# A change to a kernel

A Trainium2 kernel in Tile for eight cores. Each change is traced through the code before it is run; then its result is given, and at the end why.

## The inputs

From the reference program:

~~~python
kernel_name = 'mk_seq_postln_d1_jaxref_r8_846206'
~~~

The reference program's inputs, by name, type and shape, before any split over the cores:

~~~text
L0_attn_X: bfloat16 [2, 1024, 256]
L0_attn_ln_g: bfloat16 [256]
L0_attn_ln_b: bfloat16 [256]
L0_attn_Wq: bfloat16 [256, 256]
L0_attn_bq: bfloat16 [256]
L0_attn_Wk: bfloat16 [256, 256]
L0_attn_bk: bfloat16 [256]
L0_attn_Wv: bfloat16 [256, 256]
L0_attn_bv: bfloat16 [256]
L0_attn_Wo: bfloat16 [256, 256]
L0_attn_bo: bfloat16 [256]
L0_ffn_U: bfloat16 [8, 256, 64]
L0_ffn_V: bfloat16 [8, 64, 256]
L0_ffn_W1: bfloat16 [256, 256]
L0_ffn_b1: bfloat16 [256]
L0_ffn_W2: bfloat16 [256, 8]
L0_ffn_b2: bfloat16 [8]
~~~

## The kernel

This version passes the check below.

~~~python
import concourse.bass as bass
import concourse.tile as tile
from concourse import mybir
F32 = mybir.dt.float32
BF16 = mybir.dt.bfloat16
I32 = mybir.dt.int32
ALU = mybir.AluOpType
ACTF = mybir.ActivationFunctionType
AX = mybir.AxisListType
SHIFT = 28.0
NEG = -1.0e30
def input_shard_spec():
    return {"L0_attn_X": ("core_a", None, None)}
def kernel(tc, ins, outs):
    nc = tc.nc
    X = ins["L0_attn_X"]
    out = outs[0]
    with tc.sbuf_pool(name="cst", bufs=1) as cst, tc.sbuf_pool(name="wk", bufs=2) as wk, \
            tc.sbuf_pool(name="pp", bufs=4) as pp, \
            tc.psum_pool(name="ps_s", bufs=2) as ps_s, tc.psum_pool(name="ps_m", bufs=2) as ps_m, \
            tc.psum_pool(name="ps_a", bufs=2) as ps_a, \
            tc.manual_schedule(engines={mybir.EngineType.PE, mybir.EngineType.Pool}):
        def T(shape, dt, name):
            return cst.tile(shape, dt, name=name)
        x2 = X[0, :, :]
        xT = [T([128, 2, 512], BF16, "xT%d" % n) for n in range(2)]
        xr = [T([128, 4, 256], BF16, "xr%d" % n) for n in range(2)]
        xo = T([128, 2, 1, 256], BF16, "xo")
        wq = T([128, 2, 256], BF16, "wq")
        wkk = T([128, 2, 256], BF16, "wkk")
        wv = T([128, 2, 256], BF16, "wv")
        wo = T([128, 2, 256], BF16, "wo")
        w1 = T([128, 2, 256], BF16, "w1")
        w2 = T([128, 2, 8], BF16, "w2")
        u_sb = T([128, 2, 8, 64], BF16, "u_sb")
        vT = T([128, 2, 512], BF16, "vT")
        g = T([128, 2], BF16, "g")
        b = T([128, 2], BF16, "b")
        bq = T([128, 2], BF16, "bq")
        bv = T([128, 2], BF16, "bv")
        b1 = T([128, 2], BF16, "b1")
        bo = T([1, 256], BF16, "bo")
        b2 = T([1, 8], BF16, "b2")
        def wap(n):
            return ins[n].rearrange("(t p) e -> p t e", p=128)
        def vap(n):
            return ins[n].rearrange("(t p) -> p t", p=128)
        def xr_load(n):
            nc.scalar.dma_start(out=xr[n][:], in_=x2[512 * n:512 * (n + 1), :].rearrange("(t p) d -> p t d", p=128))
        nc.gpsimd.dma_start(out=g[:], in_=vap("L0_attn_ln_g"))
        xr_load(0)
        nc.sync.dma_start(out=wkk[:], in_=wap("L0_attn_Wk"))
        nc.sync.dma_start_transpose(out=xT[0][:], in_=x2[0:512, :])
        nc.scalar.dma_start(out=wq[:], in_=wap("L0_attn_Wq"))
        nc.scalar.dma_start(out=wv[:], in_=wap("L0_attn_Wv"))
        nc.scalar.preload_act_table_set("natural_log_exp_and_others")
        onesb = T([128, 128], BF16, "onesb")
        ident = T([128, 128], BF16, "ident")
        cen = T([128, 2, 128], BF16, "cen")
        negt = T([128, 132], BF16, "negt")
        Lw = T([128, 132], BF16, "Lw")
        L = T([128, 128], BF16, "L")
        pidx = T([128, 1], I32, "pidx")
        m_eo = T([128, 2], F32, "m_eo")
        eps = T([128, 1], F32, "eps")
        ones48 = T([128, 48], BF16, "ones48")
        vp = T([128, 8, 8, 48], BF16, "vp")
        gf = T([128, 2], F32, "gf")
        gd = T([128, 2], BF16, "gd")
        gq = T([128, 2, 256], BF16, "gq")
        gv = T([128, 2, 256], BF16, "gv")
        nc.vector.memset(onesb[:], 1.0)
        nc.vector.memset(cen[:, 1, :], -1.0 / 256)
        nc.vector.memset(eps[:], 1e-5)
        nc.vector.memset(ones48[:], 1.0)
        nc.vector.memset(ones48[:, 16:32], 0.0)
        nc.gpsimd.iota(pidx[:], pattern=[[0, 1]], base=0, channel_multiplier=1)
        nc.gpsimd.affine_select(out=ident[:], in_=onesb[:], pattern=[[-1, 128]], compare_op=ALU.is_equal,
                                fill=0.0, base=0, channel_multiplier=1)
        nc.gpsimd.dma_start(out=b[:], in_=vap("L0_attn_ln_b"))
        nc.gpsimd.dma_start(out=bq[:], in_=vap("L0_attn_bq"))
        nc.gpsimd.tensor_scalar(out=cen[:, 0, :], in0=ident[:], scalar1=-1.0 / 256, scalar2=None, op0=ALU.add)
        nc.gpsimd.memset(negt[:], NEG)
        for r in range(4):
            nc.gpsimd.affine_select(out=Lw[32 * r:32 * r + 32, :], in_=negt[32 * r:32 * r + 32, :], pattern=[[1, 132]],
                                    compare_op=ALU.is_gt, fill=0.0, base=-3, channel_multiplier=-4)
        nc.gpsimd.memset(vp[:, 0:4, :, 16:32], 0.0)
        nc.gpsimd.dma_start(out=bv[:], in_=vap("L0_attn_bv"))
        nc.gpsimd.dma_start(out=b1[:], in_=vap("L0_ffn_b1"))
        nc.gpsimd.memset(vp[:, 4:8, :, 16:32], 0.0)
        nc.gpsimd.dma_start(out=bo[:], in_=ins["L0_attn_bo"][:].unsqueeze(0))
        nc.gpsimd.dma_start(out=w2[:], in_=wap("L0_ffn_W2"))
        nc.gpsimd.dma_start(out=b2[:], in_=ins["L0_ffn_b2"][:].unsqueeze(0))
        b1f = T([128, 2], F32, "b1f")
        nc.gpsimd.tensor_copy(out=b1f[:], in_=b1[:])
        xr_load(1)
        nc.sync.dma_start_transpose(out=xT[1][:], in_=x2[512:1024, :])
        nc.sync.dma_start(out=wo[:], in_=wap("L0_attn_Wo"))
        pid_sp = nc.sync.partition_id()
        c_sp = pid_sp % 4
        nc.sync.dma_start(
            out=xo[:],
            in_=x2.rearrange("(h p c) d -> p h c d", h=2, c=4)[:, :, bass.ds(c_sp, 1), :],
        )
        for t in range(2):
            nc.sync.dma_start(out=u_sb[:, t, :, :], in_=ins["L0_ffn_U"].rearrange("k (t p) r -> t p k r", p=128)[t])
        nc.sync.dma_start(out=w1[:], in_=wap("L0_ffn_W1"))
        nc.sync.dma_start_transpose(out=vT[:], in_=ins["L0_ffn_V"].rearrange("k r d -> (k r) d"))
        st = T([128, 8, 6], F32, "st")
        mv = T([128, 8, 2], F32, "mv")
        rk = T([128, 8], F32, "rk")
        rhi = T([128, 8], BF16, "rhi")
        rlo = T([128, 8], BF16, "rlo")
        lnv = T([128, 8], F32, "lnv")
        def stats_dve(ts):
            for t in ts:
                nc.vector.bn_stats(out=st[:, t, :], in_=xr[t // 4][:, t % 4, :])
            for t in ts:
                nc.vector.bn_aggr(out=mv[:, t, :], in_=st[:, t, :])
        def stats_act(n):
            s = slice(4 * n, 4 * n + 4)
            nc.scalar.activation(out=lnv[:, s], in_=mv[:, s, 1], func=ACTF.Ln, bias=eps[:, 0:1])
            nc.scalar.activation(out=rk[:, s], in_=lnv[:, s], func=ACTF.Exp, scale=-0.5)
        def split(n):
            s = slice(4 * n, 4 * n + 4)
            nc.vector.tensor_copy(out=rhi[:, s], in_=rk[:, s])
            nc.vector.tensor_tensor(out=rlo[:, s], in0=rk[:, s], in1=rhi[:, s], op=ALU.subtract)
        def stile():
            return ps_s.tile([128, 2, 512], F32, name="s")
        def mtile(shape, dt=F32):
            return ps_m.tile(shape, dt, name="m")
        def atile():
            return ps_a.tile([128, 512], F32, name="acc")
        ck = T([128, 2, 256], BF16, "ck")
        cq = T([128, 2, 256], BF16, "cq")
        cv = T([128, 2, 256], BF16, "cv")
        kT = T([128, 2, 1024], BF16, "kT")
        qm = T([128, 2, 2, 256], BF16, "qm")
        cqv = T([128, 2], F32, "cqv")
        pbv = T([128, 2], F32, "pbv")
        cvb = T([128, 2], BF16, "cvb")
        def rB(n, p):
            for i in range(2):
                for t in range(4):
                    nc.tensor.matmul(p[:, 128 * t:128 * (t + 1)],
                                     lhsT=(rhi, rlo)[i][:, 4 * n + t:4 * n + t + 1].broadcast_to([128, 128]), rhs=ident[:],
                                     start=i == 0 and t == 0, stop=i == 1, skip_group_check=True)
        def kmm(n, T_, dst):
            for kt in range(2):
                nc.tensor.matmul(dst, lhsT=ck[:, kt, 128 * T_:128 * (T_ + 1)], rhs=xT[n][:, kt, :], start=kt == 0, stop=kt == 1)
        def qmm(h, T_, dst):
            for kt in range(2):
                nc.tensor.matmul(dst, lhsT=cq[:, kt, 128 * T_:128 * (T_ + 1)],
                                 rhs=xT[h][:, kt, :].rearrange("p (i c) -> p c i", c=4)[:, bass.ds(c_pe, 1), :],
                                 start=kt == 0, stop=kt == 1)
        def vmm(t, dst):
            for kt in range(2):
                nc.tensor.matmul(dst, lhsT=xT[t // 4][:, kt, 128 * (t % 4):128 * (t % 4 + 1)], rhs=cv[:, kt, :],
                                 start=kt == 0, stop=kt == 1)
        def vevac(t, src, eng):
            dst = vp[:, t, :, :].rearrange("p a (e x) -> p a e x", x=16)[:, :, 0:3:2, :]
            src = src.rearrange("p (a e d) -> p a e d", e=2, d=16)
            if eng is nc.scalar:
                nc.scalar.mul(out=dst, in_=src, mul=rk[:, t:t + 1])
            else:
                eng.tensor_scalar(out=dst, in0=src, scalar1=rk[:, t:t + 1], scalar2=None, op0=ALU.mult)
        def qevac(h, q, rbs):
            qt = wk.tile([128, 2, 128], F32, name="qt")
            qb = wk.tile([128, 2, 128], BF16, name="qb")
            rown = rbs.rearrange("p (i c) -> p c i", c=4)[:, bass.ds(c_dve, 1), :]
            nc.vector.tensor_tensor(out=qt[:], in0=q, in1=rown.broadcast_to([128, 2, 128]), op=ALU.mult)
            nc.vector.tensor_scalar(out=qb[:, 0, :], in0=qt[:, 0, :], scalar1=cqv[:, 0:1], scalar2=None, op0=ALU.add)
            if True:
                nc.vector.tensor_scalar(out=qb[:, 1, :], in0=qt[:, 1, :], scalar1=cqv[:, 1:2], scalar2=None, op0=ALU.add)
            for e in range(2):
                nc.vector.tensor_scalar(out=qm[:, :, e, 128 * h:128 * (h + 1)], in0=qb[:], scalar1=m_eo[:, e:e + 1],
                                        scalar2=None, op0=ALU.mult)
        def dummy(dst, n, width=512):
            for _ in range(n):
                nc.tensor.matmul(dst[:, 0:width], lhsT=onesb[:], rhs=onesb[:, 0:1].broadcast_to([128, width]), start=True, stop=True)
        with tc.manual_schedule(engines={mybir.EngineType.DVE, mybir.EngineType.Activation}):
            sA, sB = stile(), stile()
            dummy(sA[:, 1, :], 10)
            pid_pe = nc.tensor.partition_id()
            c_pe = pid_pe % 4
            pid_dve = nc.vector.partition_id()
            c_dve = pid_dve % 4
            nc.vector.tensor_scalar(out=pidx[:], in0=pidx[:], scalar1=16, scalar2=None, op0=ALU.bitwise_and)
            nc.vector.tensor_scalar(out=m_eo[:, 0:1], in0=pidx[:], scalar1=0.0, scalar2=None, op0=ALU.is_equal)
            nc.vector.tensor_scalar(out=m_eo[:, 1:2], in0=pidx[:], scalar1=0.0, scalar2=None, op0=ALU.is_gt)
            nc.vector.tensor_copy(out=gf[:], in_=g[:])
            nc.vector.tensor_scalar(out=gd[:], in0=g[:], scalar1=1.0 / 256, scalar2=None, op0=ALU.mult)
            pc_k = atile()
            for kt in range(2):
                nc.tensor.matmul(pc_k[:, 0:256], lhsT=gd[:, kt:kt + 1].broadcast_to([128, 128]), rhs=wkk[:, kt, :],
                                 start=kt == 0, stop=kt == 1)
            dummy(sA[:, 1, :], 3)
            stats_dve(range(4))
            stats_act(0)
            def gam(dst, src):
                for t in range(2):
                    nc.vector.tensor_scalar(out=dst[:, t, :], in0=src[:, t, :], scalar1=gf[:, t:t + 1], scalar2=None, op0=ALU.mult)
            def center(dst, src, ps):
                pc = ps.rearrange("p (m e) -> p m e", m=2)
                for mt in range(2):
                    for kt in range(2):
                        nc.tensor.matmul(pc[:, mt, :], lhsT=cen[:, 0 if mt == kt else 1, :], rhs=src[:, kt, :],
                                         start=kt == 0, stop=kt == 1)
                nc.scalar.copy(out=dst[:], in_=pc)
            gam(gq, wq)
            for t in range(2):
                nc.vector.scalar_tensor_tensor(out=ck[:, t, :], in0=wkk[:, t, :], scalar=gf[:, t:t + 1], in1=pc_k[:, 0:256],
                                               op0=ALU.mult, op1=ALU.subtract)
            center(cq, gq, sA[:, 0, :])
            split(0)
            gam(gv, wv)
            kmm(0, 0, sB[:, 0, :])
            rb0, rbs0 = atile(), T([128, 512], F32, "rbs0")
            rB(0, rb0)
            nc.scalar.copy(out=rbs0[:], in_=rb0[:])
            pcv = mtile([128, 512])
            center(cv, gv, pcv[:])
            pb = mtile([128, 4])
            for i, w in enumerate((wq, wv)):
                for T_ in range(2):
                    for kt in range(2):
                        nc.tensor.matmul(pb[:, 2 * i + T_:2 * i + T_ + 1], lhsT=w[:, kt, 128 * T_:128 * (T_ + 1)], rhs=b[:, kt:kt + 1],
                                         start=kt == 0, stop=kt == 1)
            pq0 = atile()
            pq0v = pq0[:, 0:256].rearrange("p (t i) -> p t i", t=2)
            for T_ in range(2):
                qmm(0, T_, pq0v[:, T_:T_ + 1, :])
            nc.vector.tensor_copy(out=L[:].unsqueeze(1), in_=Lw[:, bass.ds(3 - c_dve, 128)].unsqueeze(1))
            nc.vector.tensor_tensor(out=cqv[:], in0=pb[:, 0:2], in1=bq[:], op=ALU.add)
            nc.vector.tensor_copy(out=pbv[:], in_=pb[:, 2:4])
            nc.vector.tensor_tensor(out=kT[:, 0, 0:512], in0=sB[:, 0, :], in1=rbs0[:], op=ALU.mult)
            qevac(0, pq0v, rbs0[:])
            pv = [mtile([128, 2, 256]), None]
            for j in range(2):
                vmm(j, pv[0][:, j, :])
            kt1 = mtile([128, 512])
            kmm(0, 1, kt1[:])
            pv[1] = atile()[:].rearrange("p (a b) -> p a b", a=2)
            for j in range(2):
                vmm(2 + j, pv[1][:, j, :])
            for t in range(2):
                vevac(t, pv[0][:, t, :], nc.scalar)
            for t in range(2):
                vevac(2 + t, pv[1][:, t, :], nc.vector)
            nc.vector.tensor_tensor(out=kT[:, 1, 0:512], in0=kt1[:], in1=rbs0[:], op=ALU.mult)
            stats_dve(range(4, 8))
        uT = T([128, 4, 256], BF16, "uT")
        rbs1 = T([128, 512], F32, "rbs1")
        pq1 = []
        def f_qmm1():
            pq1.append(mtile([128, 2, 128]))
            for T_ in range(2):
                qmm(1, T_, pq1[0][:, T_:T_ + 1, :])
        def f_rb1():
            stats_act(1)
            split(1)
            nc.vector.tensor_tensor(out=cvb[:], in0=pbv[:], in1=bv[:], op=ALU.add)
            p = mtile([128, 512])
            rB(1, p)
            nc.vector.tensor_copy(out=rbs1[:], in_=p[:])
            qevac(1, pq1[0][:], rbs1[:])
        def f_k1(T_):
            def f():
                pk = mtile([128, 512])
                kmm(1, T_, pk[:])
                nc.vector.tensor_tensor(out=kT[:, T_, 512:1024], in0=pk[:], in1=rbs1[:], op=ALU.mult)
            return f
        def f_v1(tt):
            def f():
                pv = mtile([128, 2, 256])
                for j in range(2):
                    vmm(2 * tt + j, pv[:, j, :])
                for j in range(2):
                    vevac(2 * tt + j, pv[:, j, :], nc.vector)
            return f
        def f_u(jj):
            def f():
                pu = mtile([128, 2, 256], BF16)
                for j in range(2):
                    for dt in range(2):
                        nc.tensor.transpose(pu[:, j, 128 * dt:128 * (dt + 1)],
                                            u_sb[:, dt, 4 * jj + 2 * j:4 * jj + 2 * j + 2, :].rearrange("p k r -> p (k r)"), ident[:])
                nc.vector.tensor_copy(out=uT[:, 2 * jj:2 * jj + 2, :], in_=pu[:])
            return f
        yo = [T([128, 256], BF16, "y0"), T([128, 256], BF16, "y1")]
        avs = [T([128, 2, 128], BF16, "av%d" % h) for h in range(2)]
        recs = [T([128, 2, 128], F32, "rec%d" % h) for h in range(2)]
        pairs = []
        order = [(0, T_, e, 0) for T_ in range(2) for e in range(2)]
        order += [(1, T_, e, c) for c in range(2) for T_ in range(2) for e in range(2)]
        for h, T_, e, c in order:
            segs, off = [], 0
            for t in range(4 * c, 4 * c + 4):
                c0 = 32 * (t - 4 * h) if t // 4 == h else 0
                segs.append((t, c0, 128 - c0, off))
                off += 128 - c0
            pairs.append((h, T_, e, segs, off, e == 0 and c == 0, e == 1 and c == h))
        S_t, P_t, acc_t = {}, {}, {}
        def emit_S(k, rp):
            h, T_, e, segs, width, first, last = pairs[k]
            if rp == 0:
                P_t[k] = pp.tile([128, 4, 512], BF16, name="P")
            S = stile()
            if k > 0 and rp == 0:
                dummy(S[:, 0, :], 1, 256 if width == 512 else 160)
            for (t, c0, w, off) in segs:
                diag = t // 4 == h
                for rr in range(2):
                    r = 2 * rp + rr
                    nc.tensor.matmul(S[:, rr, off:off + w], lhsT=kT[32 * r:32 * r + 32, T_, 128 * t:128 * (t + 1)],
                                     rhs=qm[32 * r:32 * r + 32, T_, e, 128 * h + c0:128 * h + c0 + w],
                                     start=True, stop=not diag, skip_group_check=True)
                if diag:
                    for rr in range(2):
                        r = 2 * rp + rr
                        nc.tensor.matmul(S[:, rr, off:off + 32], lhsT=L[32 * r:32 * r + 32, :],
                                         rhs=ident[32 * r:32 * r + 32, 32 * r:32 * r + 32], start=False, stop=True,
                                         skip_group_check=True)
            nc.scalar.activation(out=P_t[k][:, 2 * rp:2 * rp + 2, 0:width], in_=S[:, :, 0:width], func=ACTF.Exp,
                                 scale=0.25, bias=-SHIFT)
        def emit_PV(k):
            h, T_, e, segs, width, first, last = pairs[k]
            if first:
                acc_t[h, T_] = atile()
            acc = acc_t[h, T_]
            P = P_t[k]
            for (t, c0, w, off) in segs:
                for o in range(2):
                    for r in range(4):
                        lhsT = vp[:, t, 4 * T_ + r, 16 * e:16 * e + 32] if o == 0 else ones48[:, 16 * e:16 * e + 32]
                        nc.tensor.matmul(acc[32 * r:32 * r + 32, 128 * o + c0:128 * o + c0 + w], lhsT=lhsT, rhs=P[:, r, off:off + w],
                                         start=first and t == 0 and o == 0, stop=True, skip_group_check=True,
                                         tile_position=(0, 32 * r))
        def fin(h, T_):
            def f():
                acc = acc_t[h, T_]
                nc.vector.reciprocal(out=recs[h][:, T_, :], in_=acc[:, 128:256])
                nc.vector.tensor_tensor(out=avs[h][:, T_, :], in0=acc[:, 0:128], in1=recs[h][:, T_, :], op=ALU.mult)
            return f
        def ln(src, dst, nm, bias):
            s6 = wk.tile([128, 6], F32, name=nm + "s")
            m2 = wk.tile([128, 2], F32, name=nm + "m")
            l = wk.tile([128, 1], F32, name=nm + "l")
            r = wk.tile([128, 1], F32, name=nm + "r")
            nc.vector.bn_stats(out=s6[:], in_=src)
            nc.vector.bn_aggr(out=m2[:], in_=s6[:])
            nc.scalar.activation(out=l[:], in_=m2[:, 1:2], func=ACTF.Ln, bias=bias)
            nc.scalar.activation(out=r[:], in_=l[:], func=ACTF.Exp, scale=-0.5)
            nc.vector.tensor_scalar(out=dst, in0=src, scalar1=m2[:, 0:1], scalar2=r[:, 0:1],
                                    op0=ALU.subtract, op1=ALU.mult)
        def tail(h):
            def pm(big=False):
                if h == 1 and big:
                    return stile()[:, 0, :]
                return mtile([128, 512])[:]
            po = pm(True)[:, 0:256]
            x1 = wk.tile([128, 256], BF16, name="x1")
            x1T = wk.tile([128, 2, 128], BF16, name="x1T")
            hT = wk.tile([128, 2, 128], BF16, name="hT")
            nm = wk.tile([128, 1], F32, name="nm")
            ex = wk.tile([128, 8], BF16, name="ex")
            es = wk.tile([128, 1], F32, name="es")
            ee = wk.tile([128, 1], F32, name="ee")
            x1e = wk.tile([128, 256], BF16, name="x1e")
            vxs = wk.tile([128, 512], F32, name="vxs")
            vx = wk.tile([128, 4, 128], BF16, name="vx")
            def s0():
                nc.tensor.matmul(po, lhsT=ident[:], rhs=xo[:, h, 0, :], start=True, stop=False)
                for T_ in range(2):
                    nc.tensor.matmul(po, lhsT=cvb[:, T_:T_ + 1].broadcast_to([128, 128]), rhs=wo[:, T_, :], start=False, stop=False)
                nc.tensor.matmul(po, lhsT=onesb[0:1, :], rhs=bo[:], start=False, stop=False)
            def s1():
                for T_ in range(2):
                    nc.tensor.matmul(po, lhsT=avs[h][:, T_, :], rhs=wo[:, T_, :], start=False, stop=T_ == 1)
                ln(po, x1[:], "l1", eps[:, 0:1])
            def s2():
                pt = mtile([128, 2, 128], BF16)
                for dt in range(2):
                    nc.tensor.transpose(pt[:, dt, :], x1[:, 128 * dt:128 * (dt + 1)], ident[:])
                nc.vector.tensor_copy(out=x1T[:], in_=pt[:])
            def s3():
                ph = [pm(True)[:, 0:128], pm()[:, 0:128]]
                for mt in range(2):
                    for kt in range(2):
                        nc.tensor.matmul(ph[mt], lhsT=w1[:, kt, 128 * mt:128 * (mt + 1)], rhs=x1T[:, kt, :],
                                         start=kt == 0, stop=kt == 1)
                    if h == 1 and mt == 1:
                        nc.scalar.activation(out=hT[:, mt, :], in_=ph[mt], func=ACTF.Relu, bias=b1f[:, mt:mt + 1])
                    else:
                        nc.vector.tensor_scalar(out=hT[:, mt, :], in0=ph[mt], scalar1=b1f[:, mt:mt + 1], scalar2=0.0,
                                                op0=ALU.add, op1=ALU.max)
            def s4():
                pl = mtile([128, 8])
                nc.tensor.matmul(pl[:], lhsT=onesb[0:1, :], rhs=b2[:], start=True, stop=False)
                for mt in range(2):
                    nc.tensor.matmul(pl[:], lhsT=hT[:, mt, :], rhs=w2[:, mt, :], start=False, stop=mt == 1)
                pvx = pm(True)
                for j in range(4):
                    for kt in range(2):
                        nc.tensor.matmul(pvx[:, 128 * j:128 * (j + 1)], lhsT=vT[:, kt, 128 * j:128 * (j + 1)], rhs=x1T[:, kt, :],
                                         start=kt == 0, stop=kt == 1)
                nc.vector.tensor_reduce(out=nm[:], in_=pl[:], axis=AX.X, op=ALU.max, negate=True)
                nc.scalar.activation(out=ex[:], in_=pl[:], func=ACTF.Exp, bias=nm[:])
                if h == 0:
                    nc.vector.tensor_copy(out=vxs[:], in_=pvx)
                else:
                    nc.scalar.copy(out=vxs[:], in_=pvx)
                nc.vector.tensor_reduce(out=es[:], in_=ex[:], axis=AX.X, op=ALU.add)
                nc.vector.tensor_scalar(out=x1e[:], in0=x1[:], scalar1=es[:], scalar2=None, op0=ALU.mult)
                nc.vector.scalar_tensor_tensor(out=ee[:], in0=es[:], scalar=1e-5, in1=es[:], op0=ALU.mult, op1=ALU.mult)
            peb = []
            def s5():
                p = mtile([128, 512])
                peb.append(p)
                for k in range(8):
                    nc.tensor.matmul(p[64 * (k % 2):64 * (k % 2) + 64, 128 * (k // 2):128 * (k // 2 + 1)],
                                     lhsT=ex[:, k:k + 1].broadcast_to([128, 64]),
                                     rhs=ident[:], start=True, stop=True, skip_group_check=True)
                for jj in range(2):
                    nc.vector.tensor_tensor(out=vx[:, 2 * jj:2 * jj + 2, :].rearrange("p a b -> p (a b)"),
                                            in0=p[:, 256 * jj:256 * (jj + 1)], in1=vxs[:, 256 * jj:256 * (jj + 1)], op=ALU.mult)
            def s6():
                pf = pm(True)[:, 0:256]
                nc.tensor.matmul(pf, lhsT=ident[:], rhs=x1e[:], start=True, stop=False)
                for j in range(4):
                    nc.tensor.matmul(pf, lhsT=vx[:, j, :], rhs=uT[:, j, :], start=False, stop=j == 3)
                ln(pf, yo[h][:], "l2", ee[:, 0:1])
            return [s0, s1, s2, s3, s4, s5, s6]
        tails = {}
        def start_tail(h, n):
            def f():
                tails[h] = tail(h)
                for i in range(n):
                    tails[h][i]()
            return f
        def st_(h, i):
            return lambda: tails[h][i]()
        def f_dummy(n, width=512):
            def f():
                d = mtile([128, 512])
                dummy(d, n, width)
            return f
        fillA = {}
        fillB = {0: [f_qmm1], 1: [f_rb1], 3: [fin(0, 0)], 4: [f_k1(0)], 5: [f_v1(2), fin(0, 1)], 6: [f_v1(3), start_tail(0, 2)],
                 7: [f_k1(1), f_u(0)], 8: [f_u(1), st_(0, 2)], 9: [fin(1, 0), st_(0, 3)], 10: [st_(0, 4)], 11: [fin(1, 1), st_(0, 5)]}
        N = len(pairs)
        emit_S(0, 0)
        emit_S(0, 1)
        for k in range(N):
            if k + 1 < N:
                emit_S(k + 1, 0)
            for f in fillA.get(k, []):
                f()
            if k + 1 < N:
                emit_S(k + 1, 1)
            if k == N - 1:
                start_tail(1, 1)()
            emit_PV(k)
            for f in fillB.get(k, []):
                f()
        tails[0][6]()
        tails[1][1]()
        for i in range(2, 7):
            tails[1][i]()
        ev = [T([128, 8, 256], BF16, "ev0"), T([128, 8, 256], BF16, "ev1")]
        with tc.collective(replica_groups=[list(range(8))], shared_outs=[ev[0][:], ev[1][:]], sems=2) as cc:
            for h in range(2):
                inc = cc.remote_dma_broadcast_einops(ev[h][:], yo[h][:], remote_sem=cc.sems[h], repeat="R p f -> S p R f")
                cc.wait_inc(cc.sems[h], inc, acquire=[ev[h][:]])
        for h in range(2):
            dst = out.rearrange("b (h p c) d -> h p b (c d)", h=2, p=128, c=4)[h]
            (nc.sync if h == 0 else nc.scalar).dma_start(out=dst, in_=ev[h][:].rearrange("p (b c) d -> p b (c d)", b=2))
~~~

## The check

Each version is built for the chip and then run in the instruction-level simulator with its race detector on. The run must end, and the outputs must be finite and agree with the reference within bounds. A version can fail by a data race, a semaphore race, a deadlock, NaN or inf, wrong values, a read of memory that it has not written, or a refusal by the build. The simulator fills memory that was never written with NaN and refuses most reads of bytes that still belong to an earlier tile. Tile gives a tile its slot at its first write; tiles of one tag take their slots in the order in which the code first writes them, while other ready work may be reordered; a deadlock over slots is found when the kernel is built. The race detector takes semaphore waits and drains, with what follows from them, as order. Queue order serves between TensorE's matmuls and transposes, except in the row-tile case below; on another engine it does not order a compute instruction's write after an earlier compute instruction's read, whatever the distance. It also counts as data races, when nothing orders them, two engines on one PSUM bank and 32-partition quadrant, reads included; two matmuls from different row tiles of one tiling mode into one bank and quadrant; and two Pool instructions in which different Q7 cores both read or both write the same 16 partitions, the cores being counted from each operand's start partition. A wait on an engine's compute instruction covers its earlier compute instructions. Most reads of SBUF or PSUM bytes last written under another tensor's name are refused, padding included.

## Change 1, to the kernel above

~~~diff
--- before.py
+++ after.py
@@ -8,7 +8,10 @@
 ACTF = mybir.ActivationFunctionType
 AX = mybir.AxisListType
 SHIFT = 28.0
+FB_ENGINES = (mybir.EngineType.PE, mybir.EngineType.DVE, mybir.EngineType.Activation)
 NEG = -1.0e30
+SUM_MIN, SUM_MAX = 1.0e-30, 1.0e30
+ALL_OK = 0x47000000
 def input_shard_spec():
     return {"L0_attn_X": ("core_a", None, None)}
 def kernel(tc, ins, outs):
@@ -19,7 +22,7 @@
             tc.sbuf_pool(name="pp", bufs=4) as pp, \
             tc.psum_pool(name="ps_s", bufs=2) as ps_s, tc.psum_pool(name="ps_m", bufs=2) as ps_m, \
             tc.psum_pool(name="ps_a", bufs=2) as ps_a, \
-            tc.manual_schedule(engines={mybir.EngineType.PE, mybir.EngineType.Pool}):
+            tc.manual_schedule(engines={mybir.EngineType.PE, mybir.EngineType.Pool, mybir.EngineType.DVE, mybir.EngineType.Activation}):
         def T(shape, dt, name):
             return cst.tile(shape, dt, name=name)
         x2 = X[0, :, :]
@@ -178,7 +181,7 @@
         def dummy(dst, n, width=512):
             for _ in range(n):
                 nc.tensor.matmul(dst[:, 0:width], lhsT=onesb[:], rhs=onesb[:, 0:1].broadcast_to([128, width]), start=True, stop=True)
-        with tc.manual_schedule(engines={mybir.EngineType.DVE, mybir.EngineType.Activation}):
+        if True:
             sA, sB = stile(), stile()
             dummy(sA[:, 1, :], 10)
             pid_pe = nc.tensor.partition_id()
@@ -308,6 +311,8 @@
             S = stile()
             if k > 0 and rp == 0:
                 dummy(S[:, 0, :], 1, 256 if width == 512 else 160)
+                if k in (3, 4):
+                    dummy(S[:, 0, :], 2)
             for (t, c0, w, off) in segs:
                 diag = t // 4 == h
                 for rr in range(2):
@@ -353,7 +358,8 @@
             nc.scalar.activation(out=r[:], in_=l[:], func=ACTF.Exp, scale=-0.5)
             nc.vector.tensor_scalar(out=dst, in0=src, scalar1=m2[:, 0:1], scalar2=r[:, 0:1],
                                     op0=ALU.subtract, op1=ALU.mult)
-        def tail(h):
+        shares = {}
+        def tail(h, share=None):
             def pm(big=False):
                 if h == 1 and big:
                     return stile()[:, 0, :]
@@ -365,10 +371,12 @@
             nm = wk.tile([128, 1], F32, name="nm")
             ex = wk.tile([128, 8], BF16, name="ex")
             es = wk.tile([128, 1], F32, name="es")
-            ee = wk.tile([128, 1], F32, name="ee")
-            x1e = wk.tile([128, 256], BF16, name="x1e")
             vxs = wk.tile([128, 512], F32, name="vxs")
-            vx = wk.tile([128, 4, 128], BF16, name="vx")
+            if share is None:
+                share = (wk.tile([128, 1], F32, name="ee"), wk.tile([128, 256], BF16, name="x1e"),
+                         wk.tile([128, 4, 128], BF16, name="vx"))
+            ee, x1e, vx = share
+            shares[h] = share
             def s0():
                 nc.tensor.matmul(po, lhsT=ident[:], rhs=xo[:, h, 0, :], start=True, stop=False)
                 for T_ in range(2):
@@ -431,6 +439,70 @@
                     nc.tensor.matmul(pf, lhsT=vx[:, j, :], rhs=uT[:, j, :], start=False, stop=j == 3)
                 ln(pf, yo[h][:], "l2", ee[:, 0:1])
             return [s0, s1, s2, s3, s4, s5, s6]
+        ok = [T([128, 2, 128], BF16, "ok%d" % h) for h in range(2)]
+        okn = [T([1, 1], F32, "okn%d" % h) for h in range(2)]
+        flag = {}
+        def guard(h, T_):
+            def f():
+                a = wk.tile([128, 128], F32, name="ga")
+                c = wk.tile([128, 128], F32, name="gc")
+                rec = recs[h][:, T_, :]
+                nc.gpsimd.tensor_scalar(out=a[:], in0=rec, scalar1=1.0 / SUM_MAX, scalar2=None, op0=ALU.is_ge)
+                nc.gpsimd.tensor_scalar(out=c[:], in0=rec, scalar1=1.0 / SUM_MIN, scalar2=None, op0=ALU.is_le)
+                nc.gpsimd.tensor_tensor(out=ok[h][:, T_, :], in0=a[:], in1=c[:], op=ALU.mult)
+            return f
+        def guard_sum(h):
+            def f():
+                p = mtile([1, 256])
+                nc.tensor.matmul(p[:], lhsT=onesb[:, 0:1], rhs=ok[h][:].rearrange("p a b -> p (a b)"), start=True, stop=True)
+                nc.vector.tensor_reduce(out=okn[h][:], in_=p[:], axis=AX.X, op=ALU.add)
+                flag[h] = nc.values_load(okn[h][:].bitcast(I32), engines=FB_ENGINES, min_val=0, max_val=ALL_OK,
+                                         skip_runtime_bounds_check_because="the count of a 0/1 tile lies in its bounds")
+            return f
+        def exact(h):
+            zr = wk.tile([128, 256], BF16, name="zr")
+            mk = wk.tile([128, 4, 128], BF16, name="mk")
+            nc.vector.memset(zr[:, 0:128], 1.0)
+            nc.vector.memset(zr[:, 128:256], 0.0)
+            for t in range(4):
+                p = mtile([128, 512])
+                nc.tensor.matmul(p[:, 0:128], lhsT=ident[32 * t:32 * t + 32, :], rhs=L[32 * t:32 * t + 32, :], start=True, stop=False)
+                nc.tensor.matmul(p[:, 0:128], lhsT=zr[32 * t:32 * t + 1, 128 - 32 * t:256 - 32 * t], rhs=negt[32 * t:32 * t + 1, 0:128],
+                                 start=False, stop=True)
+                nc.vector.tensor_copy(out=mk[:, t, :], in_=p[:, 0:128])
+            acc = atile()
+            for T_ in range(2):
+                for r in range(4):
+                    R = slice(32 * r, 32 * r + 32)
+                    for e in range(2):
+                        S = stile() if h else mtile([128, 1, 512])
+                        for c in range(h + 1):
+                            nc.tensor.matmul(S[:, c, :], lhsT=qm[R, T_, e, 128 * h:128 * h + 128], rhs=kT[R, T_, 512 * c:512 * c + 512],
+                                             start=True, stop=c < h)
+                        nc.tensor.matmul(S[:, h, :], lhsT=ident[:], rhs=mk[:].rearrange("p a b -> p (a b)"), start=False, stop=True)
+                        nm = wk.tile([128, 1], F32, name="xnm")
+                        sm = wk.tile([128, 1], F32, name="xsm")
+                        P = pp.tile([128, 4, 512], BF16, name="P")
+                        nc.vector.tensor_reduce(out=nm[:], in_=S[:, 0:h + 1, :].rearrange("p a b -> p (a b)"), axis=AX.X, op=ALU.max,
+                                                negate=True)
+                        nc.vector.tensor_scalar(out=nm[:], in0=nm[:], scalar1=0.25, scalar2=None, op0=ALU.mult)
+                        for c in range(h + 1):
+                            nc.scalar.activation(out=P[:, c, :], in_=S[:, c, :], func=ACTF.Exp, scale=0.25, bias=nm[:])
+                        Pf = P[:, 0:h + 1, :].rearrange("p a b -> p (a b)")
+                        nc.vector.tensor_reduce(out=sm[:], in_=Pf, axis=AX.X, op=ALU.add)
+                        nc.vector.reciprocal(out=sm[:], in_=sm[:])
+                        nc.vector.tensor_scalar(out=Pf, in0=Pf, scalar1=sm[:], scalar2=None, op0=ALU.mult)
+                        for c in range(h + 1):
+                            pt = mtile([128, 4, 128], BF16)
+                            PT = wk.tile([128, 4, 128], BF16, name="PT")
+                            for j in range(4):
+                                nc.tensor.transpose(pt[:, j, :], P[:, c, 128 * j:128 * (j + 1)], ident[:])
+                            nc.vector.tensor_copy(out=PT[:], in_=pt[:])
+                            for j in range(4):
+                                nc.tensor.matmul(acc[R, 0:128], lhsT=vp[:, 4 * c + j, 4 * T_ + r, 16 * e:16 * e + 32], rhs=PT[:, j, :],
+                                                 start=e == 0 and c == 0 and j == 0, stop=e == 1 and c == h and j == 3,
+                                                 skip_group_check=True, tile_position=(0, 32 * r))
+                nc.vector.tensor_copy(out=avs[h][:, T_, :], in_=acc[:, 0:128])
         tails = {}
         def start_tail(h, n):
             def f():
@@ -445,28 +517,37 @@
                 d = mtile([128, 512])
                 dummy(d, n, width)
             return f
-        fillA = {}
-        fillB = {0: [f_qmm1], 1: [f_rb1], 3: [fin(0, 0)], 4: [f_k1(0)], 5: [f_v1(2), fin(0, 1)], 6: [f_v1(3), start_tail(0, 2)],
-                 7: [f_k1(1), f_u(0)], 8: [f_u(1), st_(0, 2)], 9: [fin(1, 0), st_(0, 3)], 10: [st_(0, 4)], 11: [fin(1, 1), st_(0, 5)]}
+        def fallback(h, n):
+            with tc.If(flag[h] < ALL_OK, preferred_fallthrough_block=False):
+                exact(h)
+                ts = tail(h, shares[h])
+                for i in range(n):
+                    ts[i]()
+        fill = {0: [f_qmm1], 2: [f_rb1], 3: [f_k1(0), fin(0, 0), guard(0, 0)], 4: [f_k1(1), fin(0, 1), guard(0, 1)],
+                5: [start_tail(0, 2), guard_sum(0)], 6: [f_v1(2), st_(0, 2)], 7: [f_v1(3), st_(0, 3)],
+                8: [f_u(0), f_u(1), st_(0, 4)], 9: [fin(1, 0), guard(1, 0), st_(0, 5)], 10: [st_(0, 6)],
+                11: [fin(1, 1), guard(1, 1)]}
         N = len(pairs)
         emit_S(0, 0)
         emit_S(0, 1)
         for k in range(N):
             if k + 1 < N:
                 emit_S(k + 1, 0)
-            for f in fillA.get(k, []):
-                f()
-            if k + 1 < N:
                 emit_S(k + 1, 1)
-            if k == N - 1:
+            else:
+                fallback(0, 7)
                 start_tail(1, 1)()
             emit_PV(k)
-            for f in fillB.get(k, []):
+            for f in fill.get(k, []):
                 f()
-        tails[0][6]()
         tails[1][1]()
-        for i in range(2, 7):
-            tails[1][i]()
+        tails[1][2]()
+        tails[1][3]()
+        guard_sum(1)()
+        tails[1][4]()
+        tails[1][5]()
+        fallback(1, 6)
+        tails[1][6]()
         ev = [T([128, 8, 256], BF16, "ev0"), T([128, 8, 256], BF16, "ev1")]
         with tc.collective(replica_groups=[list(range(8))], shared_outs=[ev[0][:], ev[1][:]], sems=2) as cc:
             for h in range(2):
~~~

### Trace

1. Hunks in order.
 - Constants: `FB_ENGINES`, `SUM_MIN`, `SUM_MAX`, `ALL_OK`.
 - Outer `manual_schedule` gains DVE and Activation; the inner one becomes `if True:`.
 - `emit_S`: two more dummies into `S[:, 0, :]` at k = 3 and 4.
 - `tail`: `ee`, `x1e`, `vx` may come from `share`.
 - New `ok`, `okn`, `guard`, `guard_sum`, `exact`, with tags `ga gc zr mk xnm xsm PT` in wk and shared tags `m`, `s`, `acc`, `P`.
 - `fallback` under `tc.If`; `fill` replaces `fillA`/`fillB`; both halves of `emit_S(k+1)` come first; the final order changes.

2. `ALL_OK`. Does the pattern equal the count? `ok[h]` is [128, 2, 128], so 32768 ones when all pass, which is 2^15. Biased exponent 142 = 0x8E, shifted by 23 gives 0x47000000. Column sums of 128 over 256 columns are exact in fp32. Positive floats order as integers, so `flag[h] < ALL_OK` holds only if a sum left its range.

3. Is the branch taken on the drawn data? `rec` is 1/sum, with sum built from exp(0.25·s − 28). The range 1e-30 to 1e30 allows 0.25·s from about −41 to +97. The row sums of the drawn data likely stay inside, and a single-key row at s = 0 sums to about 7e-13. Every lane has a sum: `ones48[:, 16e:16e+32]` gives ones to 16 rows for e = 0 and to the other 16 for e = 1. The count then likely reaches 32768, so the bodies are built but skipped.

4. With four engines in emission order, does any read precede its write?
 - `qm` columns 128:256 come from `f_rb1` at fill 2; `emit_S(4)` is emitted in trip k = 3.
 - `kT[:, 0, 512:]` at fill 3 and `kT[:, 1, 512:]` at fill 4; the first c = 1 pair is k = 8, emitted in trip 7.
 - `vp` t = 4, 5 at fill 6 and t = 6, 7 at fill 7; `emit_PV(8)` follows.
 - `uT` at fill 8, read by `s6` at fill 10. `cvb` at fill 2, read by `s0` at fill 5.
 - `avs[0]` from `fin` at fills 3 and 4, read by `s1` at fill 5.
 - `fin(1, 0)` at fill 9 follows `emit_PV(9)`, the last pair of (1, 0); `fin(1, 1)` follows `emit_PV(11)`.
 Each write is emitted first.

5. Could in-order streams block over slots of tag `m` (two)? In setup: `pcv` is copied inside `center`; `pb` is read by `cqv` and `pbv` before `kt1`; `pv[0]` takes the `pcv` slot. `pq1` is live from fill 0 to fill 2, where `p` makes two; nothing else of this tag is written at fill 1. In `s4` of h = 0, `pl` and `pvx` make two, and both have their readers before `s5`. `guard_sum(0)` comes after `ln(po, ...)`. Two is never exceeded.

6. Tag `acc` (two slots). (0,0) opens at PV 0, (0,1) at PV 2, (1,0) at PV 4 after `fin(0, 0)`, (1,1) at PV 6 after `fin(0, 1)`. `fallback(0, 7)` in trip 11 needs one more while (1,1) stays open for `emit_PV(11)`; (1,0) was finished at fill 9. One slot is free. In `fallback(1, 6)` all earlier ones are done.

7. Tag `s`. `emit_S(k+1, 0)` and `(k+1, 1)` in a row take both slots; each follows an Exp of pair k already emitted on ACT. `po` of h = 1 comes after `emit_S(11, 1)`, whose Exp is emitted too. `exact(0)` uses `mtile`, and `exact(1)` comes when no score tile is pending.

8. Tag `P`, four slots. P(11) is written before `fallback(0, 7)` and read after it by `emit_PV(11)`. `exact(0)` takes 16 P tiles one after another. Would the fourth need P(11)'s slot? Slots come from a free pool, so P(11) holds one and the other three serve the 16, each freed by its transposes inside the body. A strict rotation would block here; allocation from the free pool closes it.

9. wk across the branch. Would a second `tail(0)` break `ee`, `x1e`, `vx`? They are passed through `shares[h]`, so no new tile of those tags is allocated. For h = 1 the outer `tails[1][6]` reads the same `x1e`, `vx`, `ee` that `fallback(1, 6)` would rewrite in `s4` and `s5`. `x1` and others get new tiles; the older ones had their last access in `s4` or `s5`, so two slots suffice.

10. Engines in the bodies: `exact` and `tail` issue only PE, DVE and ACT work, which is `FB_ENGINES`. The flag is loaded on those three at `guard_sum`, after the DVE reduce of `okn`. Each waits on an earlier emission, so no cycle. How the builder lowers `tc.If` under a manual schedule is not shown.

11. Legality of the new operands. `guard` on Pool reads and writes SBUF only (`recs`, `a`, `c`, `ok`), all from partition 0, so each core keeps its own 16 partitions. `guard_sum` writes one row of 256 fp32 to one bank, read by DVE. `okn` is fp32 viewed as I32, four bytes. In `exact` the K = 32 and K = 1 matmuls start at 32t on both operands, the same row tile. `S[:, c, :]` is 512 fp32, one bank each. `zr[..., 128 - 32t:256 - 32t]` spans 32:160 at t = 3 and 128:256 at t = 0, inside 256. Transposes go bf16 to a bf16 tile, 512 elements with aligned pairs. `sm` is fp32, so no narrow sum.

12. The dummies. Do 512-wide dummies in `S[:, 0, :]` at k = 3, 4 leave anything behind? Each score matmul has `start=True`, which overwrites its own columns, and Exp reads only `0:width`. For k = 3 the width is 128 + 96 + 64 + 32 = 320, all written by the segments. They are K = 128 before K = 32 tiles, a different tiling mode, on the same engine.

13. Space. PSUM: 2·2 + 2 + 2 = 8 banks, unchanged. SBUF grows by about 8 to 10 KiB in wk and cst, small growth.

14. The last fetch. `yo[0]` is written at fill 10 and perhaps in the branch; `yo[1]` by `tails[1][6]`. Both precede the broadcast, which depends on them through Tile. The values match the earlier version, as only order, skipped work, and the guards, `guard_sum` and dummies, whose results the output does not use, differ.

15. Weighing: no certain fault was found. The riskiest access is P(11) held across `fallback(0, 7)`, closed by free-pool slots with `P` freed inside each trip; next is the lowering of the branch, which is not visible. The forecast is that the version would pass.

Verdict before the run: it passes the check (chance of passing: 77 in 100).

### Result

The version deadlocked.

~~~text
concourse.bass_interp.DeadlockException: Deadlock detected!
Tile P_1287 (needed by I-1260, BassTileConditionalBlock from kernel.py::521) is waiting for a slot of tag 'P' (without tag= or offset=, a tile's tag is its name) of pool 'pp' (bufs=4); only 1 of that tag's slots is held (by P_1175), but this control-flow block can't start until as many are free as its body uses.
If the tiles on a line above must be live at the same time, raise bufs= for their tag or give some of them another tag.
Core 0, ins I-1743, InstMatmult from kernel.py::381 deadlocked waiting for instruction I-1260, BassTileConditionalBlock from kernel.py::521 to start in instruction I-1743
Core 0, ins I-1744, InstMatmult from kernel.py::383 deadlocked waiting for instruction I-1743, InstMatmult from kernel.py::381 to start in instruction I-1744
Core 0, ins I-1745, InstMatmult from kernel.py::383 deadlocked waiting for instruction I-1744, InstMatmult from kernel.py::383 to start in instruction I-1745
Core 0, ins I-1746, InstMatmult from kernel.py::384 deadlocked waiting for instruction I-1745, InstMatmult from kernel.py::383 to start in instruction I-1746
Core 0, ins I-1747, InstMatmult from kernel.py::341 deadlocked waiting for instruction I-1746, InstMatmult from kernel.py::384 to start in instruction I-1747
Core 0, ins I-1748, InstMatmult from kernel.py::341 deadlocked waiting for instruction I-1747, InstMatmult from kernel.py::341 to start in instruction I-1748
Core 0, ins I-1749, InstMatmult from kernel.py::341 deadlocked waiting for instruction I-1747, InstMatmult from kernel.py::341 to start in instruction I-1749
Core 0, ins I-1750, InstMatmult from kernel.py::341 deadlocked waiting for instruction I-1748, InstMatmult from /op
~~~

## Trying a fix

The message says that the block I-1260 cannot start: P_1287, of tag 'P' (`bufs=4`), lacks a slot while P_1175 holds one, because a block starts only when as many slots are free as its body uses. `exact(0)` writes 2·4·2 = 16 `P` tiles, so it likely counts all four. P_1175 is likely P(11), written in `emit_S(11, 0)` and last read by `emit_PV(11)`, which follows `fallback(0, 7)` on PE in code order; I-1743 and the later matmuls printed wait behind the block. The text is cut. Step 8's three circulating slots do not meet this rule. `P = pp.tile(...)` in `exact` set it off. The body needs slots that no open tile holds. A tag of its own in `wk` supplies two and leaves the branch's place alone.

~~~diff
--- before.py
+++ after.py
@@ -483,5 +483,5 @@
                         nm = wk.tile([128, 1], F32, name="xnm")
                         sm = wk.tile([128, 1], F32, name="xsm")
-                        P = pp.tile([128, 4, 512], BF16, name="P")
+                        P = wk.tile([128, 4, 512], BF16, name="xP")
                         nc.vector.tensor_reduce(out=nm[:], in_=S[:, 0:h + 1, :].rearrange("p a b -> p (a b)"), axis=AX.X, op=ALU.max,
                                                 negate=True)
~~~

No tile outside the bodies has the tag `xP`, so both its slots are free at each block, and P(11) can stay open. The body's other tags fit: `acc` needs one slot beside the open (1, 1), `m` is drained after fill 10, and `exact(0)` takes no `s`. Two slots of 4 KiB add 8 KiB per partition, which looks affordable. The main remaining risk is a fault in the branch's lowering or in `fallback(1, 6)` that the deadlock hid. Chance of passing: 80 in 100.

The patched version passed the check.

The run confirms that the block can start once `exact` takes its tiles from `xP`; the patched version was not run on a chip. By step 3 both bodies are skipped on the drawn data, so the run does not show that their values are right. The patch cures the fault and keeps the place of `fallback(0, 7)`. It gives up 8 KiB per partition, and the body's P tiles have two slots instead of four.

## Why change 1 failed

The deciding rule comes from the message: a control-flow block "can't start until as many are free as its body uses". The original kernel also runs `start_tail(1, 1)()` before `emit_PV(11)`, but it has no `tc.If`, so nothing claimed tag `P` as a unit. The build stops while the instructions are being ordered, so no program exists and nothing reaches a chip.

The trace in hindsight. Step 8 reached the exact place, put the right question and closed it falsely: "Slots come from a free pool, so P(11) holds one and the other three serve the 16, each freed by its transposes inside the body." It assumed that the slots for a conditional body need only come free tile by tile, as in straight code, and missed that the block can't start until as many are free as its body uses. Tile schedules an If body as one discrete unit, which should have raised the question of what the unit must own before it starts.

Step 10's "Each waits on an earlier emission, so no cycle" is false for the same reason: the block waits on a release emitted later. Step 15 repeats step 8's false closing ("closed by free-pool slots").

Step 6 holds under the block rule too: `exact` takes one `acc` tile and one of the two slots is free. Step 9's two wk slots also hold: the body's `tail` makes one new tile per name, and the wk names of `exact` are used nowhere outside it, which is as true of `xP` in the patched version. The 16 of step 8 and the 320 of step 12 recount correctly.

To carry over. When the body of a control-flow block such as `tc.If` allocates tiles from a tag used outside it, count the tag's slots for the whole body at its start, and check that the tiles of that tag still held for readers that the schedule keeps behind the block, as PE's manual order does with `emit_PV(11)`, leave that many free.
